# A change to a kernel

A Trainium2 kernel in raw Bass. Each change is traced through the code before it is run; then its result is given, and at the end why.

## The inputs

From the reference program:

~~~python
kernel_name = 'mk_adj_preln_d2_adj_r2_8e2663'
~~~

The reference program's inputs, by name, type and shape:

~~~text
x: float32 [128, 128, 128]
adj: float32 [128, 128]
L0_gnn_W1: float32 [128, 128]
L0_gnn_b1: float32 [128]
L0_gnn_W2: float32 [128, 128]
L0_gnn_b2: float32 [128]
L1_gnn_Wg0: float32 [128, 128]
L1_gnn_bg0: float32 [128]
L1_gnn_Wg1: float32 [128, 128]
L1_gnn_bg1: float32 [128]
L1_gnn_Wih: float32 [4, 512, 128]
L1_gnn_Whh: float32 [4, 512, 128]
L1_gnn_bih: float32 [4, 512]
L1_gnn_bhh: float32 [4, 512]
~~~

## The kernel

This version passes the check below. Parts that the changes do not touch are left out, as marked.

~~~python
from contextlib import ExitStack
import concourse.bass as bass
from concourse import mybir
F32 = mybir.dt.float32
F16 = mybir.dt.float16
I32 = mybir.dt.int32
ALU = mybir.AluOpType
ACT = mybir.ActivationFunctionType
AX_X = mybir.AxisListType.X
N = 128
NB = 128
CB = 4
CW = CB * N
GROUP = 4
GROUPS = NB // (CB * GROUP)
EARLY = (GROUPS - 1) * GROUP * CB
SKIPS = 4
GATES = 4
EPS = 1e-5
LOAD_PARTS = 8
STEPS = N - 2
STATS_FROM, STATS_SINGLE = 20, 42
UNROLL = 2
STARTS = (0, UNROLL, STATS_FROM, STATS_SINGLE, 64, 84, 106, STEPS)
STRETCHES = [(first, end, first, 0 if first < STATS_FROM else 2 if first < STATS_SINGLE else 1)
             for first, end in zip(STARTS[:-1], STARTS[1:])]
assert sum((end - first) * stats for first, end, _, stats in STRETCHES) == NB
SHIFTS = 12
LOCAL_PASSES = 2
HALF = N // 2
CELL_MARGIN = 0.02
PIVOT_OPS = 4
REFINEMENTS = 4
CLOSE = 2e-6
DEFLATED = 3.4e-7
BIG = 1e18
TINY = 1e-30
GATE_BLOCK = (0, 2, 1, 3)
GATE_FUNC = (ACT.Sigmoid, ACT.Tanh, ACT.Sigmoid, ACT.Sigmoid)
I_, G_, F_, O_ = range(4)
LSTM_BATCHES = {1: 4, 2: 8, 3: 8, 4: 16}
LO_SCALE = 2048.0
WEIGHT_TOP = 2.0 ** 14
EXPONENT_BITS = 0x7F800000
SPLIT_BLOCKS = 2 * (SKIPS - 1) * GATES
SPLIT = SPLIT_BLOCKS * N
def gates_of(step):
    return [I_, G_, F_, O_] if step > 0 else [I_, G_, O_]
def lstm_plan():
    plan, units, gates, prods = {}, 0, 0, 0
    for p in range(1, SKIPS + 1):
        iters = NB // LSTM_BATCHES[p] // 2
        per_gates = 2 * sum(len(gates_of(s)) for s in range(p))
        per_prods = 2 * (p - 1)
        plan[p] = dict(iters=iters, units0=units, gates0=gates, prods0=prods,
                       units=2 * p, gates=per_gates, prods=per_prods)
        units += iters * 2 * p
        gates += iters * per_gates
        prods += iters * per_prods
    return plan, units
PLAN, UNITS = lstm_plan()
def unit_offsets(stream, step):
    gates = sum(2 * len(gates_of(s)) for s in range(step)) + stream * len(gates_of(step))
    prods = 2 * (step - 1) + stream if step > 0 else 0
    return 2 * step + stream, gates, prods
def build_program(nc, x, adj, W1, b1, W2, b2, Wg0, bg0, Wg1, bg1, Wih, Whh, bih, bhh, out):
    with ExitStack() as ctx:
        def sb(name, shape):
            return ctx.enter_context(nc.sbuf_tensor(name, shape, F32))
        def sem(name):
            return ctx.enter_context(nc.semaphore(name))
        X = sb("X", [N, NB * N])
        H = sb("H", [N, NB * N])
        gate_weights = sb("gate_weights", [N, GATES * N])
        split_weights = ctx.enter_context(nc.sbuf_tensor("split_weights", [N, 3 * SPLIT], F16))
        w_hi, w_lo, w_hi_small = (split_weights[:, i * SPLIT:(i + 1) * SPLIT] for i in range(3))
        ident16 = ctx.enter_context(nc.sbuf_tensor("ident16", [N, 2 * N], F16))
        ident = sb("ident", [N, N + 2])
        ones = sb("ones", [N, N])
        below = sb("below", [N, N])
        adj_s = sb("adj_s", [N, N])
        adj_T = sb("adj_T", [N, N])
        U = sb("U", [N, N])
        U_T = sb("U_T", [N, N])
        w1, w2 = sb("w1", [N, N]), sb("w2", [N, N])
        wg0, wg1 = sb("wg0", [N, N]), sb("wg1", [N, N])
        bias_rows = sb("bias_rows", [20, N])
        bias_rows2 = sb("bias_rows2", [16, N])
        bias_cols = sb("bias_cols", [N, 20])
        b1_col, b2_col, bg0_col, bg1_col = (bias_cols[:, i:i + 1] for i in range(16, 20))
        b2_row, bg1_row = sb("b2_row", [N, N]), sb("bg1_row", [N, N])
        bg0_term = sb("bg0_term", [N, N])
        ln_stats = sb("ln_stats", [N, 6 * NB])
        ln_mean2, ln_var = sb("ln_mean2", [N, NB]), sb("ln_var", [N, NB])
        ln_scale, ln_shift = sb("ln_scale", [N, NB]), sb("ln_shift", [N, NB])
        small = sb("small", [N, 32])
        sign_tmp = sb("sign_tmp", [N, 64])
        const_cols = sb("const_cols", [N, 4])
        small_cols = sb("small_cols", [N, 5])
        e_pair, below_now = small_cols[:, 0:2], small_cols[:, 2:3]
        e_diag, e_now = e_pair[:, 0:1], e_pair[:, 1:2]
        neg_e2_old, neg_e2_new = small_cols[:, 3:4], small_cols[:, 4:5]
        tiny_col, eps_col, row_index = (const_cols[:, i:i + 1] for i in range(3))
        shift_index = sb("shift_index", [N, SHIFTS])
        col_index = sb("col_index", [N, N])
        work = sb("work", [N, 12 * CW])
        taken = [0]
        def tile(width=N):
            taken[0] += width
            assert taken[0] <= 12 * CW
            return work[:, taken[0] - width:taken[0]]
        lap, AX, B, Q_T, scratch = tile(), tile(N + 1), tile(), tile(), tile()
        A, x_col = AX[:, 0:N], AX[:, N:N + 1]
        next_row, Z, x_diag, e_next = tile(), tile(), tile(), tile(1)
        d_row, e_row, neg_e2 = tile(), tile(), tile()
        pivots = tile(N * SHIFTS)
        recips, shifts, counts = tile(2 * SHIFTS), tile(SHIFTS), tile(SHIFTS)
        neg_shifts, pivot_now, pivot_sum = tile(SHIFTS), tile(SHIFTS), tile(SHIFTS)
        d_less_lam, q_fwd, q_bwd, r_fwd, r_bwd = tile(), tile(), tile(), tile(), tile()
        Y, Y_T, LU, E = tile(), tile(), tile(), tile()
        pivots_v = pivots.rearrange("p (k s) -> p k s", s=SHIFTS)
        def slot(i):
            return work[:, i * CW:(i + 1) * CW]
        ln_slot = [slot(j) for j in range(GROUP)]
        slot_a = [slot(GROUP + j) for j in range(GROUP)]
        slot_b = [slot(2 * GROUP + j) for j in range(GROUP)]
        gate_slot = [[slot(6 * a + g) for g in range(4)] for a in range(2)]
        c_slot = [slot(6 * a + 4) for a in range(2)]
        h_slot = [slot(6 * a + 5).bitcast(F16) for a in range(2)]
        def tanh_slot(a, p):
            return slot(6 * a + 5) if p == 1 else gate_slot[a][G_]
        w_max, w_max2, w_root, w_power, w_scale, w_descale = (sign_tmp[:, i:i + 1] for i in range(52, 58))
        Xv = X[:, :].rearrange("p (b d) -> p b d", d=N)
        H16 = H[:, :].bitcast(F16)
        Hv = H16.rearrange("p (b k t) -> p b k t", k=2, t=N)
        staged_weights = H[:, 0:2 * SKIPS * GATES * N].rearrange("p (m c) -> p m c", c=N)
        used_blocks = [m for m in range(2 * SKIPS * GATES) if not SKIPS * GATES <= m < SKIPS * GATES + GATES]
        N_BLOCKS = len(used_blocks)
        scaled_weights = H[:, NB * N - SPLIT:]
        squares = H[:, 2 * SKIPS * GATES * N:2 * SKIPS * GATES * N + SPLIT]
        bank = [ctx.enter_context(nc.psum_tensor(f"bank{i}", [N, 512], F32)) for i in range(8)]
        p_x, p_row, p_prod, p_q = (bank[i][:, 0:N] for i in range(4))
        v_col = small[:, 14:15]
        p_norm2, p_alpha, p_diag = bank[2][:, N:N + 1], bank[4][:, 0:1], bank[5][:, 0:1]
        small_loaded, weights_loaded, x_loaded = sem("small_loaded"), sem("weights_loaded"), sem("x_loaded")
        stored, consts = sem("stored"), sem("consts")
        degree_psum, degree_ready, degree_root = sem("degree_psum"), sem("degree_ready"), sem("degree_root")
        inv_root_ready, inv_root_row = sem("inv_root_ready"), sem("inv_root_row")
        half_lap_ready, half_lap_T = sem("half_lap_ready"), sem("half_lap_T")
        setup_pe, setup_step = sem("setup_pe"), sem("setup_step")
        blocks_turned, blocks_copied = sem("blocks_turned"), sem("blocks_copied")
        dve_step = sem("dve_step")
        a_ready, x_col_ready, x_diag_ready = sem("a_ready"), sem("x_col_ready"), sem("x_diag_ready")
        e_next_ready, next_row_psum, next_row_ready = sem("e_next_ready"), sem("next_row_psum"), sem("next_row_ready")
        prod_ready, norm_ready, v_ready, tv_ready = sem("prod_ready"), sem("norm_ready"), sem("v_ready"), sem("tv_ready")
        bv_ready, vq_ready, q_ready = sem("bv_ready"), sem("vq_ready"), sem("q_ready")
        ln_var_ready, ln_std_ready, ln_scales, ln1_done = sem("ln_var_ready"), sem("ln_std_ready"), sem("ln_scales"), sem("ln1_done")
        radius_ready, radius_row, diag_psum, pivot_step = sem("radius_ready"), sem("radius_row"), sem("diag_psum"), sem("pivot_step")
        alpha_psum, columns_ready = sem("alpha_psum"), sem("columns_ready")
        alpha_ready, index_sum_ready, index_ready = sem("alpha_ready"), sem("index_sum_ready"), sem("index_ready")
        tri_ready, tri_rows = sem("tri_ready"), sem("tri_rows")
        fwd_pivot, bwd_pivot, fwd_recip, bwd_recip = sem("fwd_pivot"), sem("bwd_pivot"), sem("fwd_recip"), sem("bwd_recip")
        fwd_nonzero, bwd_nonzero = sem("fwd_nonzero"), sem("bwd_nonzero")
        y_norm2, y_norm, y_ready, y_turned, y_copied = sem("y_norm2"), sem("y_norm"), sem("y_ready"), sem("y_turned"), sem("y_copied")
        qy_psum, u_ready, ut_ready = sem("qy_psum"), sem("u_ready"), sem("ut_ready")
        lu_psum, lu_ready, gram_psum, rayleigh_psum = sem("lu_psum"), sem("lu_ready"), sem("gram_psum"), sem("rayleigh_psum")
        lam_ready, lam_row, e_ready, correction_psum = sem("lam_ready"), sem("lam_row"), sem("e_ready"), sem("correction_psum")
        signed_ready, signed_turned, vectors_ready = sem("signed_ready"), sem("signed_turned"), sem("vectors_ready")
        ln_slot_ready, agg_psum, agg_ready = sem("ln_slot_ready"), sem("agg_psum"), sem("agg_ready")
        hidden_psum, hidden_ready, mlp_psum, mlp_ready = sem("hidden_psum"), sem("hidden_ready"), sem("mlp_psum"), sem("mlp_ready")
        back_psum, x1_ready, ln2_ready = sem("back_psum"), sem("x1_ready"), sem("ln2_ready")
        stats_ready = sem("stats_ready")
        z_psum, z_ready, g0_psum, g0_biased, g0_ready = sem("z_psum"), sem("z_ready"), sem("g0_psum"), sem("g0_biased"), sem("g0_ready")
        g1_psum, g1_ready, mix_psum, state_ready = sem("g1_psum"), sem("g1_ready"), sem("mix_psum"), sem("state_ready")
        gate_psum, gate_ready, c_ready, tanh_ready = sem("gate_psum"), sem("gate_ready"), sem("c_ready"), sem("tanh_ready")
        h_ready, cell_prod, product_ready, hi_ready = sem("h_ready"), sem("cell_prod"), sem("product_ready"), sem("hi_ready")
        squares_ready, w_max_ready, w_max_row, w_max2_ready = sem("squares_ready"), sem("w_max_ready"), sem("w_max_row"), sem("w_max2_ready")
        w_root_ready, w_scale_ready, weights_scaled, weights_split = sem("w_root_ready"), sem("w_scale_ready"), sem("weights_scaled"), sem("weights_split")
        h_turned, result_ready = sem("h_turned"), sem("result_ready")
        GATES_AHEAD, H_AHEAD, STATES_AHEAD, X1_AHEAD = 8, 2, GROUP, GROUP
        def rows4(a):
            return a.rearrange("p (b d) -> p b d", d=N)
        def windows(p, b0, step, part):
            return Hv[:, bass.ds(b0, LSTM_BATCHES[p]), part, step:step + p * (N // p - 1) + 1:p]
        def unit(t, p):
            nb, nw = LSTM_BATCHES[p], N // p
            return t[:, 0:nb * nw].rearrange("p (b w) -> p b w", w=nw)
        block = ctx.enter_context(nc.Block())
        @block.sync
        def _(sp):
            sp.dma_start(adj_s[:, :], adj).then_inc(small_loaded, 16)
            for i, a in enumerate((b1, b2, bg0, bg1)):
                sp.dma_start(bias_rows[16 + i:17 + i, :], a.rearrange("(o c) -> o c", o=1)).then_inc(weights_loaded, 16)
            sp.dma_start(bias_rows[0:16, :], bih.rearrange("p (g r) -> (p g) r", r=N)).then_inc(weights_loaded, 16)
            sp.dma_start(bias_rows2[:, :], bhh.rearrange("p (g r) -> (p g) r", r=N)).then_inc(weights_loaded, 16)
            for t, a in ((w1, W1), (w2, W2), (wg0, Wg0), (wg1, Wg1)):
                sp.dma_start(t[:, :], a).then_inc(weights_loaded, 16)
            sp.dma_start(staged_weights[:, 0:16, :], Wih.rearrange("p (g r) c -> r (p g) c", r=N)).then_inc(weights_loaded, 16)
            sp.dma_start(staged_weights[:, 16:32, :], Whh.rearrange("p (g r) c -> r (p g) c", r=N)).then_inc(weights_loaded, 16)
            part = NB // LOAD_PARTS
            for q in range(LOAD_PARTS):
                sp.dma_start(Xv[:, q * part:(q + 1) * part, :],
                             x[q * part:(q + 1) * part].rearrange("b n d -> n b d")).then_inc(x_loaded, 16)
            with sp.Fori(0, NB // CB) as c:
# ... lines 205 to 208 left out
        WEIGHT_LOADS = 16 * 12
        @block.gpsimd
        def _(gp):
# ... lines 212 to 216 left out
            pool.memset(below[:, :], 1.0).then_inc(consts, 1)
            pool.iota(shift_index[:, :], [[1, SHIFTS]], base=1, channel_multiplier=0,
                      allow_small_or_imprecise_dtypes=True).then_inc(consts, 1)
            pool.iota(col_index[:, :], [[1, N]], base=0, channel_multiplier=0,
# ... lines 221 to 229 left out
            pool.tensor_copy(ident16[:, 0:N], ident[:, 0:N]).then_inc(consts, 1)
            pool.tensor_scalar(ident16[:, N:2 * N], ident[:, 0:N], 1.0 / LO_SCALE, None, ALU.mult).then_inc(consts, 1)
            gp.wait_ge(weights_loaded, WEIGHT_LOADS)
            half, first, per = SPLIT // 2, GATES * N, SKIPS * GATES * N
# ... lines 234 to 239 left out
            pool.tensor_tensor(w_lo, scaled_weights, w_hi, ALU.subtract).then_inc(weights_split, 1)
            pool.tensor_scalar(w_hi_small, w_hi, 1.0 / LO_SCALE, None, ALU.mult).then_inc(weights_split, 1)
            gp.wait_ge(ln1_done, NB)
            gp.wait_ge(vectors_ready, 1)
# ... lines 244 to 250 left out
        def _(act):
            A_ = nc.scalar
# ... lines 253 to 256 left out
            def reflect_act(k, w):
                act.wait_ge(x_col_ready, k + 1)
                A_.activation(x_diag[:, w:N], ident[:, w:N], ACT.Copy, scale=x_col).then_inc(x_diag_ready, 1)
                A_.copy(e_pair, ident[:, bass.ds(k, 2)]).then_inc(columns_ready, 1)
                A_.copy(below_now, below[:, bass.ds(k + 1, 1)]).then_inc(columns_ready, 1)
                act.wait_ge(prod_ready, k + 1)
                A_.activation(small[:, 10:11], p_norm2, ACT.Sqrt, bias=tiny_col).then_inc(norm_ready, 1)
                act.wait_ge(next_row_psum, k + 1)
                A_.copy(next_row[:, w:N], p_row[:, w:N]).then_inc(next_row_ready, 1)
                A_.copy(e_next, ident[:, bass.ds(k + 2, 1)]).then_inc(e_next_ready, 1)
# ... lines 267 to 270 left out
            def ln_std(b0, b1):
                A_.activation(ln_var[:, b0:b1], ln_var[:, b0:b1], ACT.Sqrt, bias=eps_col, scale=1.0 / N).then_inc(ln_std_ready, 1)
# ... lines 273 to 307 left out
            def first_layer(g):
                for j in range(GROUP):
                    act.wait_ge(agg_psum, g * GROUP + (j + 1))
                    A_.copy(slot_a[j], bank[j][:, :]).then_inc(agg_ready, 1)
                for j in range(GROUP):
                    act.wait_ge(hidden_psum, g * GROUP + (j + 1))
                    A_.activation(slot_b[j], bank[4 + j][:, :], ACT.Relu, bias=b1_col).then_inc(hidden_ready, 1)
# ... lines 315 to 320 left out
            def normalise(g, j):
                for b in range(CB):
                    at = g * (GROUP * CB) + (j * CB + b)
                    last = A_.activation(ln_slot[j][:, b * N:(b + 1) * N], X[:, bass.ds(at * N, N)], ACT.Relu,
                                         bias=ln_shift[:, bass.ds(at, 1)], scale=ln_scale[:, bass.ds(at, 1)])
                last.then_inc(ln2_ready, 1)
            def second_layer(g, more):
                for j in range(GROUP):
                    act.wait_ge(g0_biased, g * GROUP + (j + 1))
                    A_.activation(slot_b[j], slot_b[j], ACT.Relu).then_inc(g0_ready, 1)
                if more:
                    for j in range(GROUP):
                        act.wait_ge(z_psum, g * GROUP + (j + 1))
                        normalise(g + 1, j)
                for j in range(GROUP):
                    act.wait_ge(mix_psum, g * GROUP + (j + 1))
                    A_.activation(H[:, bass.ds(g * (GROUP * CW) + j * CW, CW)], bank[4 + j][:, :], ACT.Relu).then_inc(state_ready, 1)
# ... lines 338 to 347 left out
            for p in range(1, SKIPS + 1):
                L = PLAN[p]
# ... lines 350 to 363 left out
                    def tanh_c(a, s):
                        u, _, _ = unit_offsets(a, s)
                        act.wait_ge(c_ready, it * L['units'] + (L['units0'] + u + 1))
                        A_.activation(unit(tanh_slot(a, p), p), unit(c_slot[a], p), ACT.Tanh).then_inc(tanh_ready, 1)
# ... lines 368 to 378 left out
        def _(pe):
            T = nc.tensor
            def mm(dst, lhsT, rhs, **kw):
                return T.matmul(dst, lhsT, rhs, start=kw.get("start", True), stop=kw.get("stop", True))
            pe.wait_ge(small_loaded, 16)
            pe.wait_ge(consts, 10)
# ... lines 385 to 451 left out
            def per_batch(dst, src, rhs):
                for b in range(CB):
                    last = mm(dst[:, b * N:(b + 1) * N], src[:, b * N:(b + 1) * N], rhs)
                return last
            pe.wait_ge(vectors_ready, 1)
            with pe.Fori(0, GROUPS) as g:
                def nth(j):
                    return g * GROUP + (j + 1)
                for j in range(GROUP):
                    pe.wait_ge(ln_slot_ready, nth(j))
# ... lines 462 to 472 left out
            with pe.Fori(0, GROUPS) as g:
                def nth(j):
                    return g * GROUP + (j + 1)
                for j in range(GROUP):
                    pe.wait_ge(ln2_ready, nth(j))
# ... lines 478 to 488 left out
            def high_passes(dst, m, hi, first):
                mm(dst, w_lo[:, m * N:(m + 1) * N], hi, start=first, stop=False)
                return mm(dst, w_hi[:, m * N:(m + 1) * N], hi, start=False, stop=False)
            def low_pass(dst, m, lo, last):
                return mm(dst, w_hi_small[:, m * N:(m + 1) * N], lo, start=False, stop=last)
            pe.wait_ge(weights_split, 3)
            pe.wait_ge(consts, 12)
# ... lines 496 to 533 left out
            def turn_back(c, j, read):
                if read is not None:
                    pe.wait_ge(result_ready, read)
                for b in range(CB):
                    at = c * (2 * CB) + (j * CB + b)
                    dst = bank[j][:, b * N:(b + 1) * N]
                    mm(dst, H16[:, bass.ds(at * (2 * N), N)], ident16[:, 0:N], stop=False)
                    last = mm(dst, H16[:, bass.ds(at * (2 * N) + N, N)], ident16[:, N:2 * N], start=False)
                last.then_inc(h_turned, 1)
            pe.wait_ge(h_ready, UNITS - PLAN[SKIPS]['units'] + H_AHEAD)
            pe.wait_ge(gate_ready, PLAN[SKIPS]['gates0'] + PLAN[SKIPS]['iters'] * PLAN[SKIPS]['gates'] + GATES_AHEAD)
            for j in range(2):
                turn_back(0, j, None)
            with pe.Fori(1, NB // CB // 2) as c:
                for j in range(2):
                    turn_back(c, j, c * 2 + (j - 1))
        @block.vector
        def _(dve):
            V = nc.vector
            done = [0]
            def then(ins):
                done[0] += 1
                ins.then_inc(dve_step, 1)
                dve.wait_ge(dve_step, done[0])
            def c(i):
                return small[:, i:i + 1]
            def stt(dst, in0, scalar, in1, op0, op1):
                return V.scalar_tensor_tensor(dst, in0, scalar, in1, op0, op1)
            def diagonal(dst, src):
                return V.tensor_tensor_reduce(scratch, src, ident[:, 0:N], 1.0, 0.0, ALU.mult, ALU.add, dst)
            dve.wait_ge(small_loaded, 16)
            dve.wait_ge(consts, 10)
# ... lines 566 to 569 left out
            then(V.tensor_tensor(c(0), c(2), bank[0][:, 0:1], ALU.add))
            then(V.tensor_scalar(c(1), c(0), 0.0, None, ALU.is_gt))
            then(stt(c(2), c(1), -1.0, c(0), ALU.mult, ALU.add))
            V.tensor_scalar(c(3), c(2), 1.0, None, ALU.add).then_inc(degree_ready, 1)
            dve.wait_ge(degree_root, 1)
            then(V.reciprocal(c(5), c(4)))
            then(V.tensor_tensor(c(7), c(5), c(5), ALU.mult))
            then(stt(c(8), c(7), -0.5, c(3), ALU.mult, ALU.mult))
# ... lines 578 to 588 left out
            then(V.tensor_tensor(Z, lap, ident[:, 0:N], ALU.subtract))
            then(stt(scratch, Z, -1.0, Z, ALU.mult, ALU.max))
            V.tensor_reduce(c(22), scratch, AX_X, ALU.add).then_inc(radius_ready, 1)
            dve.wait_ge(radius_row, 1)
            then(V.tensor_reduce(c(23), bank[6][:, 0:N], AX_X, ALU.max))
            then(V.tensor_scalar(c(24), c(23), 1.0001, 1e-3, ALU.mult, ALU.add))
            then(V.tensor_scalar(low, c(24), -1.0, 1.0, ALU.mult, ALU.add))
            then(V.tensor_scalar(cell, c(24), 2.0 / (N * SHIFTS), None, ALU.mult))
            then(V.tensor_scalar(width, cell, float(SHIFTS), None, ALU.mult))
            then(V.tensor_scalar(tmp, row_index, width, low, ALU.mult, ALU.add))
            then(V.tensor_scalar(shifts, shift_index[:, :], cell, tmp, ALU.mult, ALU.add))
            then(V.tensor_scalar(neg_shifts, shifts, -1.0, None, ALU.mult))
            then(V.memset(pivot_now, 1.0))
            then(V.memset(counts, 0.0))
# ... lines 603 to 607 left out
            V.tensor_copy(Q_T, ident[:, 0:N]).then_inc(q_ready, 1)
            before, OPS = done[0], 13
            sgn, neg_abs, sigma, nonzero = c(11), c(12), c(10), c(13)
            alpha, beta, nden, rden, ntau, tv_col, bv = c(15), c(16), c(17), c(18), c(19), c(20), c(21)
            next_v, next_b = c(8), c(9)
            def reflect(k, w, stats, with_pivot, first_stats):
                step = [0]
                def ops(ins):
                    step[0] += 1
                    ins.then_inc(dve_step, 1)
                def after(n):
                    dve.wait_ge(dve_step, k * OPS + (before + n))
                def statistics(i):
                    b = k * stats + (i + first_stats)
                    V.bn_stats(ln_stats[:, bass.ds(b * 6, 6)], X[:, bass.ds(b * N, N)])
                def pivot_op(n):
                    return k * PIVOT_OPS + (n - PIVOT_OPS)
                if with_pivot:
                    V.reciprocal(recips[:, 0:SHIFTS], pivot_now).then_inc(pivot_step, 1)
                if stats > 0:
                    statistics(0)
                if with_pivot:
                    dve.wait_ge(pivot_step, pivot_op(1))
                    stt(pivot_sum, recips[:, 0:SHIFTS], neg_e2_old, neg_shifts, ALU.mult, ALU.add).then_inc(pivot_step, 1)
                if stats > 1:
                    statistics(1)
# ... lines 634 to 636 left out
                dve.wait_ge(alpha_ready, k + 1)
                ops(stt(neg_abs, alpha, -1.0, alpha, ALU.mult, ALU.min))
                ops(V.tensor_scalar(sgn, alpha, 0.0, 2.0, ALU.is_ge, ALU.mult))
                if with_pivot:
                    dve.wait_ge(pivot_step, pivot_op(2))
                    V.tensor_scalar(pivot_now, pivot_sum, p_diag, TINY, ALU.add, ALU.add).then_inc(pivot_step, 1)
                    after(2)
                    V.tensor_copy(neg_e2_old, neg_e2_new).then_inc(pivot_step, 1)
# ... lines 645 to 650 left out
                after(3)
                ops(V.reciprocal(rden, nden))
                after(4)
                stt(v_col, e_now, beta, x_col, ALU.mult, ALU.add).then_inc(v_ready, 1)
# ... lines 655 to 663 left out
                ops(stt(next_v, alpha, beta, below_now, ALU.add, ALU.mult))
                ops(V.tensor_scalar(neg_e2_new, p_norm2, -1.0, -TINY, ALU.mult, ALU.add))
                after(10)
                V.tensor_tensor_reduce(scratch[:, w:N], B[:, w:N], p_x[:, w:N], ntau, 0.0, ALU.mult, ALU.add, bv).then_inc(bv_ready, 1)
# ... lines 668 to 677 left out
            for first, end, w, stats in STRETCHES:
# ... lines 679 to 683 left out
                stats_before += (end - first) * stats
            done[0] = before + STEPS * OPS
            dve.wait_ge(a_ready, STEPS + 1)
            V.tensor_tensor(x_diag, ident[:, 0:N], A, ALU.mult).then_inc(tri_ready, 1)
            V.tensor_tensor(Z, ident[:, 1:N + 1], A, ALU.mult).then_inc(tri_ready, 1)
            def ln_variance(b0, b1):
                def half(i):
                    return ln_stats[:, 6 * b0 + i:6 * (b1 - 1) + i + 1:6]
                var, mean2 = ln_var[:, b0:b1], ln_mean2[:, b0:b1]
                then(V.tensor_tensor(var, half(1), half(4), ALU.subtract))
                then(stt(var, var, N / 4.0, var, ALU.mult, ALU.mult))
                then(V.tensor_tensor(var, var, half(2), ALU.add))
                then(V.tensor_tensor(mean2, half(1), half(4), ALU.add))
                V.tensor_tensor(var, var, half(5), ALU.add).then_inc(ln_var_ready, 1)
            def ln_factors(n, b0, b1):
                dve.wait_ge(ln_std_ready, n)
                V.reciprocal(ln_scale[:, b0:b1], ln_var[:, b0:b1]).then_inc(ln_scales, 1)
                dve.wait_ge(ln_scales, 2 * n - 1)
                stt(ln_shift[:, b0:b1], ln_mean2[:, b0:b1], -0.5, ln_scale[:, b0:b1], ALU.mult, ALU.mult).then_inc(ln_scales, 1)
            ln_variance(0, NB)
            dve.wait_ge(tri_rows, 2)
            then(V.tensor_copy(d_row, p_x))
            then(V.tensor_copy(e_row, p_row))
            ln_factors(1, 0, NB)
            dve.wait_ge(weights_loaded, WEIGHT_LOADS)
            V.tensor_tensor(bias_rows[0:16, :], bias_rows[0:16, :], bias_rows2[:, :], ALU.add).then_inc(setup_step, 1)
            dve.wait_ge(squares_ready, 2)
            V.tensor_reduce(w_max, squares, AX_X, ALU.max).then_inc(w_max_ready, 1)
            dve.wait_ge(w_max_row, 1)
            then(V.tensor_reduce(w_max2, p_q, AX_X, ALU.max))
            V.tensor_scalar(w_max2, w_max2, TINY, None, ALU.max).then_inc(w_max2_ready, 1)
            dve.wait_ge(w_root_ready, 1)
            then(V.tensor_scalar(w_power.bitcast(I32), w_root.bitcast(I32), EXPONENT_BITS, None, ALU.bitwise_and))
            then(V.tensor_scalar(w_descale, w_power, 1.0 / WEIGHT_TOP, None, ALU.mult))
            V.reciprocal(w_scale, w_descale).then_inc(w_scale_ready, 1)
            then(stt(scratch, e_row, -1.0, e_row, ALU.mult, ALU.mult))
            then(V.tensor_scalar(neg_e2, scratch, 1e-30, None, ALU.subtract))
            for j in range(STEPS - 1, N):
                then(V.reciprocal(recips[:, 0:SHIFTS], pivot_now))
                then(stt(pivot_sum, recips[:, 0:SHIFTS], neg_e2[:, j - 1:j], neg_shifts, ALU.mult, ALU.add))
                then(V.tensor_scalar(pivot_now, pivot_sum, d_row[:, j:j + 1], TINY, ALU.add, ALU.add))
                then(stt(counts, pivot_now, 0.0, counts, ALU.is_lt, ALU.add))
            def nonzero_pivot(pivot):
                return V.tensor_scalar(pivot, pivot, TINY, None, ALU.add)
            def count_negative(ps, go):
                all_shifts = shifts.unsqueeze(1).to_broadcast([N, HALF, SHIFTS])
                V.tensor_tensor(pivots_v[:, 0:HALF, :], d_row[:, 0:HALF].unsqueeze(2).to_broadcast([N, HALF, SHIFTS]),
                                all_shifts, ALU.subtract).then_inc(fwd_pivot, 1)
                V.tensor_tensor(pivots_v[:, HALF:N, :], d_row[:, HALF:N].unsqueeze(2).to_broadcast([N, HALF, SHIFTS]),
                                all_shifts, ALU.subtract).then_inc(bwd_pivot, 1)
                for k in range(1, HALF):
                    q = N - 1 - k
                    dve.wait_ge(fwd_pivot, ps * HALF + k)
                    nonzero_pivot(pivots_v[:, k - 1, :]).then_inc(fwd_nonzero, 1)
                    dve.wait_ge(bwd_pivot, ps * HALF + k)
                    nonzero_pivot(pivots_v[:, q + 1, :]).then_inc(bwd_nonzero, 1)
                    dve.wait_ge(fwd_nonzero, ps * (HALF - 1) + k)
                    V.reciprocal(recips[:, 0:SHIFTS], pivots_v[:, k - 1, :]).then_inc(fwd_recip, 1)
                    dve.wait_ge(bwd_nonzero, ps * (HALF - 1) + k)
                    V.reciprocal(recips[:, SHIFTS:2 * SHIFTS], pivots_v[:, q + 1, :]).then_inc(bwd_recip, 1)
                    dve.wait_ge(fwd_recip, ps * (HALF - 1) + k)
                    stt(pivots_v[:, k, :], recips[:, 0:SHIFTS], neg_e2[:, k - 1:k], pivots_v[:, k, :],
                        ALU.mult, ALU.add).then_inc(fwd_pivot, 1)
                    dve.wait_ge(bwd_recip, ps * (HALF - 1) + k)
                    stt(pivots_v[:, q, :], recips[:, SHIFTS:2 * SHIFTS], neg_e2[:, q:q + 1], pivots_v[:, q, :],
                        ALU.mult, ALU.add).then_inc(bwd_pivot, 1)
                dve.wait_ge(fwd_pivot, ps * HALF + HALF)
                dve.wait_ge(bwd_pivot, ps * HALF + HALF)
                go(nonzero_pivot(pivots_v[:, HALF - 1, :]))
                go(V.reciprocal(recips[:, 0:SHIFTS], pivots_v[:, HALF - 1, :]))
                go(stt(pivots_v[:, HALF, :], recips[:, 0:SHIFTS], neg_e2[:, HALF - 1:HALF], pivots_v[:, HALF, :],
                       ALU.mult, ALU.add))
                go(V.tensor_scalar(pivots, pivots, 0.0, None, ALU.is_lt))
                go(V.tensor_reduce(counts, pivots.rearrange("p (k s) -> p s k", s=SHIFTS), AX_X, ALU.add))
            then(V.tensor_tensor(pivots.rearrange("p (s j) -> p s j", s=SHIFTS),
                                 col_index[:, :].unsqueeze(1).to_broadcast([N, SHIFTS, N]),
                                 counts.unsqueeze(2).to_broadcast([N, SHIFTS, N]), ALU.is_ge))
            V.tensor_reduce(B, pivots.rearrange("p (s j) -> p j s", s=SHIFTS), AX_X, ALU.add).then_inc(index_sum_ready, 1)
            dve.wait_ge(index_ready, 1)
            then(stt(tmp, bank[2][:, 0:1], cell, low, ALU.mult, ALU.add))
            then(stt(low, cell, -CELL_MARGIN, tmp, ALU.mult, ALU.add))
            then(V.tensor_scalar(width, cell, 1.0 + 2 * CELL_MARGIN, None, ALU.mult))
            pass0, PASS_OPS = done[0], 12
            with dve.Fori(0, LOCAL_PASSES) as ps:
                step = [0]
                def then_pass(ins):
                    step[0] += 1
                    ins.then_inc(dve_step, 1)
                    dve.wait_ge(dve_step, ps * PASS_OPS + (pass0 + step[0]))
                then_pass(V.tensor_scalar(cell, width, 1.0 / (SHIFTS + 1), None, ALU.mult))
                then_pass(V.tensor_scalar(shifts, shift_index[:, :], cell, low, ALU.mult, ALU.add))
                count_negative(ps, then_pass)
                then_pass(V.tensor_scalar(shifts, counts, row_index, None, ALU.is_le))
                then_pass(V.tensor_reduce(below_count, shifts, AX_X, ALU.add))
                then_pass(stt(tmp, below_count, cell, low, ALU.mult, ALU.add))
                then_pass(V.tensor_copy(low, tmp))
                then_pass(V.tensor_copy(width, cell))
                assert step[0] == PASS_OPS
            done[0] = pass0 + LOCAL_PASSES * PASS_OPS
            lam = c(28)
            then(stt(lam, width, 0.5, low, ALU.mult, ALU.add))
            then(V.tensor_scalar(d_less_lam, d_row, lam, None, ALU.subtract))
            V.tensor_copy(q_fwd[:, 0:1], d_less_lam[:, 0:1]).then_inc(fwd_pivot, 1)
            V.tensor_copy(q_bwd[:, N - 1:N], d_less_lam[:, N - 1:N]).then_inc(bwd_pivot, 1)
            pivots0, recips0 = LOCAL_PASSES * HALF, LOCAL_PASSES * (HALF - 1)
            for k in range(1, N):
                q = N - 1 - k
                dve.wait_ge(fwd_pivot, pivots0 + k)
                nonzero_pivot(q_fwd[:, k - 1:k]).then_inc(fwd_nonzero, 1)
                dve.wait_ge(bwd_pivot, pivots0 + k)
                nonzero_pivot(q_bwd[:, q + 1:q + 2]).then_inc(bwd_nonzero, 1)
                dve.wait_ge(fwd_nonzero, recips0 + k)
                V.reciprocal(r_fwd[:, k - 1:k], q_fwd[:, k - 1:k]).then_inc(fwd_recip, 1)
                dve.wait_ge(bwd_nonzero, recips0 + k)
                V.reciprocal(r_bwd[:, q + 1:q + 2], q_bwd[:, q + 1:q + 2]).then_inc(bwd_recip, 1)
                dve.wait_ge(fwd_recip, recips0 + k)
                stt(q_fwd[:, k:k + 1], r_fwd[:, k - 1:k], neg_e2[:, k - 1:k], d_less_lam[:, k:k + 1],
                    ALU.mult, ALU.add).then_inc(fwd_pivot, 1)
                dve.wait_ge(bwd_recip, recips0 + k)
                stt(q_bwd[:, q:q + 1], r_bwd[:, q + 1:q + 2], neg_e2[:, q:q + 1], d_less_lam[:, q:q + 1],
                    ALU.mult, ALU.add).then_inc(bwd_pivot, 1)
            dve.wait_ge(fwd_pivot, pivots0 + N)
            dve.wait_ge(bwd_pivot, pivots0 + N)
            twist = x_diag
            then(V.tensor_tensor(scratch, q_fwd, q_bwd, ALU.add))
            then(V.tensor_tensor(twist, scratch, d_less_lam, ALU.subtract))
            then(stt(scratch, twist, -1.0, twist, ALU.mult, ALU.max))
            then(V.tensor_reduce(tmp, scratch, AX_X, ALU.min))
            then(V.tensor_scalar(twist, scratch, tmp, None, ALU.is_le))
            ratio_up, ratio_down = Z, B
            then(V.memset(ratio_up[:, 0:1], 0.0))
            then(V.memset(ratio_down[:, N - 1:N], 0.0))
            then(stt(ratio_up[:, 1:N], r_bwd[:, 1:N], -1.0, e_row[:, 0:N - 1], ALU.mult, ALU.mult))
            then(stt(ratio_down[:, 0:N - 1], r_fwd[:, 0:N - 1], -1.0, e_row[:, 0:N - 1], ALU.mult, ALU.mult))
            then(V.tensor_scalar(ratio_up, ratio_up, BIG, -BIG, ALU.min, ALU.max))
            then(V.tensor_scalar(ratio_down, ratio_down, BIG, -BIG, ALU.min, ALU.max))
            then(V.tensor_tensor_scan(q_fwd, ratio_up, twist, 0.0, ALU.mult, ALU.add))
            then(V.tensor_tensor_scan(q_bwd[:, ::-1], ratio_down[:, ::-1], twist[:, ::-1], 0.0, ALU.mult, ALU.add))
            then(V.tensor_tensor(scratch, q_fwd, q_bwd, ALU.add))
            then(V.tensor_tensor(Z, scratch, twist, ALU.subtract))
            V.tensor_tensor_reduce(scratch, Z, Z, 1.0, 0.0, ALU.mult, ALU.add, c(30)).then_inc(y_norm2, 1)
            dve.wait_ge(y_norm, 1)
            then(V.reciprocal(tmp, c(31)))
            V.tensor_scalar(Y_T, Z, tmp, None, ALU.mult).then_inc(y_ready, 1)
            dve.wait_ge(y_turned, 1)
            V.tensor_copy(Y, p_x).then_inc(y_copied, 1)
            def s(a, b):
                return sign_tmp[:, a:b]
            ends, deflated, tmp7 = s(0, 7), s(8, 15), s(16, 23)
            e8, e4, e2, left, left2 = s(24, 32), s(32, 36), s(36, 38), s(38, 39), s(39, 41)
            quarter, t2, half, t1, whole, final, sign = s(41, 43), s(43, 45), s(45, 47), s(47, 48), s(48, 49), s(49, 50), s(50, 51)
            dve.wait_ge(y_ready, 1)
            then(V.tensor_scalar(tmp7, e_row[:, 15:N - 1:16], 0.0, 2.0, ALU.is_ge, ALU.mult))
            then(V.tensor_scalar(deflated, tmp7, -1.0, None, ALU.add))
            then(V.tensor_tensor(tmp7, deflated, Y_T[:, 16:N:16], ALU.mult))
            then(V.tensor_tensor(ends, tmp7, Y_T[:, 15:N - 1:16], ALU.add))
            then(V.tensor_tensor(tmp7, ends, e_row[:, 15:N - 1:16], ALU.mult))
            then(stt(deflated, tmp7, -1.0, tmp7, ALU.mult, ALU.max))
            then(V.tensor_scalar(deflated, deflated, DEFLATED, None, ALU.is_le))
            then(V.tensor_tensor(scratch, Y_T, Y_T, ALU.mult))
            then(V.tensor_reduce(e8, scratch.rearrange("p (b c) -> p b c", b=8), AX_X, ALU.add))
            then(V.tensor_reduce(e4, e8.rearrange("p (b c) -> p b c", b=4), AX_X, ALU.add))
            then(V.tensor_reduce(e2, e4.rearrange("p (b c) -> p b c", b=2), AX_X, ALU.add))
            then(V.tensor_tensor(left, e2[:, 0:1], e2[:, 1:2], ALU.is_ge))
            then(V.tensor_tensor(left2, e4[:, 0:4:2], e4[:, 1:4:2], ALU.is_ge))
            def choose(dst, tmp_, flag, yes, no):
                then(V.tensor_tensor(tmp_, yes, no, ALU.subtract))
                then(V.tensor_tensor(dst, tmp_, flag, ALU.mult))
                then(V.tensor_tensor(dst, dst, no, ALU.add))
# ... lines 853 to 856 left out
            then(V.tensor_scalar(t1, final, 0.0, -2.0, ALU.is_ge, ALU.mult))
            then(V.tensor_scalar(sign, t1, 1.0, None, ALU.add))
            dve.wait_ge(qy_psum, 2)
            V.tensor_copy(U[:, :], p_row).then_inc(u_ready, 1)
            V.tensor_copy(U_T[:, :], p_prod).then_inc(ut_ready, 1)
            refine0, REFINE_OPS = done[0], 14
            with dve.Fori(0, REFINEMENTS) as r:
                step = [0]
                def then_refine(ins):
                    step[0] += 1
                    ins.then_inc(dve_step, 1)
                    dve.wait_ge(dve_step, r * REFINE_OPS + (refine0 + step[0]))
# ... lines 869 to 873 left out
                then_refine(stt(R, p_x, -1.0, ident[:, 0:N], ALU.mult, ALU.add))
                then_refine(V.reciprocal(c(2), c(0)))
                dve.wait_ge(rayleigh_psum, r + 1)
                then_refine(diagonal(c(1), p_prod))
# ... lines 878 to 881 left out
                dve.wait_ge(lam_ready, r + 1)
                then_refine(V.tensor_scalar(gap, p_q, lam_col, None, ALU.subtract))
                then_refine(stt(scratch, gap, -1.0, gap, ALU.mult, ALU.max))
                then_refine(V.tensor_scalar(scratch, scratch, CLOSE, None, ALU.is_le))
                then_refine(V.tensor_tensor(gap, gap, scratch, ALU.add))
                then_refine(V.reciprocal(d_less_lam, gap))
                then_refine(V.tensor_tensor(B, B, d_less_lam, ALU.mult))
                then_refine(stt(gap, R, 0.5, B, ALU.mult, ALU.subtract))
                then_refine(V.tensor_tensor(gap, gap, scratch, ALU.mult))
# ... lines 891 to 895 left out
                assert step[0] == REFINE_OPS
            done[0] = refine0 + REFINEMENTS * REFINE_OPS
            dve.wait_ge(ut_ready, REFINEMENTS + 1)
            V.tensor_scalar(U_T[:, :], U_T[:, :], sign, None, ALU.mult).then_inc(signed_ready, 1)
            dve.wait_ge(signed_turned, 1)
            V.tensor_copy(U[:, :], p_x).then_inc(vectors_ready, 1)
            dve.wait_ge(setup_step, 6)
            def per_row(t):
                return t[:, :].unsqueeze(1).to_broadcast([N, CB, N])
            def add_b2(g):
                for j in range(GROUP):
                    dve.wait_ge(mlp_psum, g * GROUP + (j + 1))
                    V.tensor_tensor(rows4(slot_a[j]), rows4(bank[j][:, :]), per_row(b2_row), ALU.add).then_inc(mlp_ready, 1)
            def add_residual(g):
                for j in range(GROUP):
                    chunk = X[:, bass.ds(g * (GROUP * CW) + j * CW, CW)]
                    dve.wait_ge(back_psum, g * GROUP + (j + 1))
                    V.tensor_tensor(chunk, chunk, bank[4 + j][:, :], ALU.add).then_inc(x1_ready, 1)
                    dve.wait_ge(x1_ready, g * GROUP + (j + 1 + X1_AHEAD))
                    dve.wait_ge(x_loaded, 16 * LOAD_PARTS)
                    for b in range(CB):
                        at = g * (GROUP * CB) + (j * CB + b)
                        last = V.bn_stats(ln_stats[:, bass.ds(at * 6, 6)], X[:, bass.ds(at * N, N)])
                last.then_inc(stats_ready, 1)
# ... lines 920 to 929 left out
            def second_layer_sums(g):
                for j in range(GROUP):
                    dve.wait_ge(z_psum, g * GROUP + (j + 1))
                    V.tensor_copy(slot_a[j], bank[j][:, :]).then_inc(z_ready, 1)
                for j in range(GROUP):
                    dve.wait_ge(g0_psum, g * GROUP + (j + 1))
                    V.tensor_tensor(rows4(slot_b[j]), rows4(bank[4 + j][:, :]), per_row(bg0_term), ALU.add).then_inc(g0_biased, 1)
                for j in range(GROUP):
                    dve.wait_ge(g1_psum, g * GROUP + (j + 1))
                    V.tensor_tensor(rows4(slot_a[j]), rows4(bank[j][:, :]), per_row(bg1_row), ALU.add).then_inc(g1_ready, 1)
# ... lines 940 to 943 left out
            for p in range(1, SKIPS + 1):
                L, nb = PLAN[p], LSTM_BATCHES[p]
                with dve.Fori(0, L['iters']) as it:
                    def cell_state(a, s_):
# ... lines 948 to 952 left out
                        if s_ == 0:
                            V.tensor_tensor(c_, i_, g_, ALU.mult).then_inc(c_ready, 1)
                            return
                        V.tensor_tensor(i_, i_, g_, ALU.mult).then_inc(cell_prod, 1)
                        dve.wait_ge(gate_ready, it * L['gates'] + (gates0 + 3))
# ... lines 958 to 960 left out
                    def hidden_state(a, s_):
# ... lines 962 to 970 left out
                        dve.wait_ge(product_ready, it * L['units'] + (L['units0'] + u + 1 + H_AHEAD))
                        V.tensor_scalar(hi, product, 1.0 / LO_SCALE, None, ALU.mult).then_inc(hi_ready, 1)
                        dve.wait_ge(hi_ready, it * L['units'] + (L['units0'] + u + 1))
                        stt(lo, hi, -LO_SCALE, product, ALU.mult, ALU.add).then_inc(h_ready, 1)
# ... lines 975 to 989 left out
_INS = ['x', 'adj', 'L0_gnn_W1', 'L0_gnn_b1', 'L0_gnn_W2', 'L0_gnn_b2', 'L1_gnn_Wg0', 'L1_gnn_bg0', 'L1_gnn_Wg1',
        'L1_gnn_bg1', 'L1_gnn_Wih', 'L1_gnn_Whh', 'L1_gnn_bih', 'L1_gnn_bhh']
_OUTS = [((NB, N, N), 'float32')]
def kernel(**inputs):
# ... lines 994 to 999 left out
    for name in _INS:
        a = _np.ascontiguousarray(inputs[name])
        arrays[f"in_{name}_dram"] = a
        args.append(nc.dram_tensor(f"in_{name}_dram", a.shape, _mybir.dt.from_np(a.dtype), kind="ExternalInput").ap())
    for i, (shape, dtype) in enumerate(_OUTS):
        dt = _mybir.dt.from_np(_np.dtype(dtype))
        args.append(nc.dram_tensor(f"out_{i}_dram", shape, dt, kind="ExternalOutput").ap())
    build_program(nc, *args)
    r = _run(nc, [arrays], core_ids=[0])
    return r.results[0]["out_0_dram"]
~~~

## The check

Each version is built for the chip and then run in the instruction-level simulator with its race detector on. The run must end, and the outputs must be finite and agree with the reference within bounds. A version can fail by a data race, a semaphore race, a deadlock, NaN or inf, wrong values, a read of memory that it has not written, or a refusal by the build. The simulator fills memory that was never written with NaN and refuses most reads of bytes that still belong to an earlier tile.

## Change 1, to the kernel above

~~~diff
--- before.py
+++ after.py
@@ -35,6 +35,7 @@
 DEFLATED = 3.4e-7
 BIG = 1e18
 TINY = 1e-30
+HUGE = 1e30
 GATE_BLOCK = (0, 2, 1, 3)
 GATE_FUNC = (ACT.Sigmoid, ACT.Tanh, ACT.Sigmoid, ACT.Sigmoid)
 I_, G_, F_, O_ = range(4)
@@ -116,7 +117,8 @@
         pivots = tile(N * SHIFTS)
         recips, shifts, counts = tile(2 * SHIFTS), tile(SHIFTS), tile(SHIFTS)
         neg_shifts, pivot_now, pivot_sum = tile(SHIFTS), tile(SHIFTS), tile(SHIFTS)
-        d_less_lam, q_fwd, q_bwd, r_fwd, r_bwd = tile(), tile(), tile(), tile(), tile()
+        d_less_lam, q_both, r_both = tile(), tile(2 * N), tile(2 * N)
+        q_fwd, q_bwd, r_fwd, r_bwd = q_both[:, 0:N], q_both[:, N:2 * N], r_both[:, 0:N], r_both[:, N:2 * N]
         Y, Y_T, LU, E = tile(), tile(), tile(), tile()
         pivots_v = pivots.rearrange("p (k s) -> p k s", s=SHIFTS)
         def slot(i):
@@ -160,7 +162,6 @@
         alpha_ready, index_sum_ready, index_ready = sem("alpha_ready"), sem("index_sum_ready"), sem("index_ready")
         tri_ready, tri_rows = sem("tri_ready"), sem("tri_rows")
         fwd_pivot, bwd_pivot, fwd_recip, bwd_recip = sem("fwd_pivot"), sem("bwd_pivot"), sem("fwd_recip"), sem("bwd_recip")
-        fwd_nonzero, bwd_nonzero = sem("fwd_nonzero"), sem("bwd_nonzero")
         y_norm2, y_norm, y_ready, y_turned, y_copied = sem("y_norm2"), sem("y_norm"), sem("y_ready"), sem("y_turned"), sem("y_copied")
         qy_psum, u_ready, ut_ready = sem("qy_psum"), sem("u_ready"), sem("ut_ready")
         lu_psum, lu_ready, gram_psum, rayleigh_psum = sem("lu_psum"), sem("lu_ready"), sem("gram_psum"), sem("rayleigh_psum")
@@ -723,8 +724,6 @@
                 then(stt(pivot_sum, recips[:, 0:SHIFTS], neg_e2[:, j - 1:j], neg_shifts, ALU.mult, ALU.add))
                 then(V.tensor_scalar(pivot_now, pivot_sum, d_row[:, j:j + 1], TINY, ALU.add, ALU.add))
                 then(stt(counts, pivot_now, 0.0, counts, ALU.is_lt, ALU.add))
-            def nonzero_pivot(pivot):
-                return V.tensor_scalar(pivot, pivot, TINY, None, ALU.add)
             def count_negative(ps, go):
                 all_shifts = shifts.unsqueeze(1).to_broadcast([N, HALF, SHIFTS])
                 V.tensor_tensor(pivots_v[:, 0:HALF, :], d_row[:, 0:HALF].unsqueeze(2).to_broadcast([N, HALF, SHIFTS]),
@@ -734,12 +733,8 @@
                 for k in range(1, HALF):
                     q = N - 1 - k
                     dve.wait_ge(fwd_pivot, ps * HALF + k)
-                    nonzero_pivot(pivots_v[:, k - 1, :]).then_inc(fwd_nonzero, 1)
+                    V.reciprocal(recips[:, 0:SHIFTS], pivots_v[:, k - 1, :]).then_inc(fwd_recip, 1)
                     dve.wait_ge(bwd_pivot, ps * HALF + k)
-                    nonzero_pivot(pivots_v[:, q + 1, :]).then_inc(bwd_nonzero, 1)
-                    dve.wait_ge(fwd_nonzero, ps * (HALF - 1) + k)
-                    V.reciprocal(recips[:, 0:SHIFTS], pivots_v[:, k - 1, :]).then_inc(fwd_recip, 1)
-                    dve.wait_ge(bwd_nonzero, ps * (HALF - 1) + k)
                     V.reciprocal(recips[:, SHIFTS:2 * SHIFTS], pivots_v[:, q + 1, :]).then_inc(bwd_recip, 1)
                     dve.wait_ge(fwd_recip, ps * (HALF - 1) + k)
                     stt(pivots_v[:, k, :], recips[:, 0:SHIFTS], neg_e2[:, k - 1:k], pivots_v[:, k, :],
@@ -749,7 +744,6 @@
                         ALU.mult, ALU.add).then_inc(bwd_pivot, 1)
                 dve.wait_ge(fwd_pivot, ps * HALF + HALF)
                 dve.wait_ge(bwd_pivot, ps * HALF + HALF)
-                go(nonzero_pivot(pivots_v[:, HALF - 1, :]))
                 go(V.reciprocal(recips[:, 0:SHIFTS], pivots_v[:, HALF - 1, :]))
                 go(stt(pivots_v[:, HALF, :], recips[:, 0:SHIFTS], neg_e2[:, HALF - 1:HALF], pivots_v[:, HALF, :],
                        ALU.mult, ALU.add))
@@ -763,7 +757,7 @@
             then(stt(tmp, bank[2][:, 0:1], cell, low, ALU.mult, ALU.add))
             then(stt(low, cell, -CELL_MARGIN, tmp, ALU.mult, ALU.add))
             then(V.tensor_scalar(width, cell, 1.0 + 2 * CELL_MARGIN, None, ALU.mult))
-            pass0, PASS_OPS = done[0], 12
+            pass0, PASS_OPS = done[0], 11
             with dve.Fori(0, LOCAL_PASSES) as ps:
                 step = [0]
                 def then_pass(ins):
@@ -789,12 +783,8 @@
             for k in range(1, N):
                 q = N - 1 - k
                 dve.wait_ge(fwd_pivot, pivots0 + k)
-                nonzero_pivot(q_fwd[:, k - 1:k]).then_inc(fwd_nonzero, 1)
+                V.reciprocal(r_fwd[:, k - 1:k], q_fwd[:, k - 1:k]).then_inc(fwd_recip, 1)
                 dve.wait_ge(bwd_pivot, pivots0 + k)
-                nonzero_pivot(q_bwd[:, q + 1:q + 2]).then_inc(bwd_nonzero, 1)
-                dve.wait_ge(fwd_nonzero, recips0 + k)
-                V.reciprocal(r_fwd[:, k - 1:k], q_fwd[:, k - 1:k]).then_inc(fwd_recip, 1)
-                dve.wait_ge(bwd_nonzero, recips0 + k)
                 V.reciprocal(r_bwd[:, q + 1:q + 2], q_bwd[:, q + 1:q + 2]).then_inc(bwd_recip, 1)
                 dve.wait_ge(fwd_recip, recips0 + k)
                 stt(q_fwd[:, k:k + 1], r_fwd[:, k - 1:k], neg_e2[:, k - 1:k], d_less_lam[:, k:k + 1],
@@ -805,6 +795,8 @@
             dve.wait_ge(fwd_pivot, pivots0 + N)
             dve.wait_ge(bwd_pivot, pivots0 + N)
             twist = x_diag
+            then(V.tensor_scalar(q_both, q_both, HUGE, -HUGE, ALU.min, ALU.max))
+            then(V.tensor_scalar(r_both, r_both, HUGE, -HUGE, ALU.min, ALU.max))
             then(V.tensor_tensor(scratch, q_fwd, q_bwd, ALU.add))
             then(V.tensor_tensor(twist, scratch, d_less_lam, ALU.subtract))
             then(stt(scratch, twist, -1.0, twist, ALU.mult, ALU.max))
~~~

### Trace

1. The diff, in order.
- `HUGE = 1e30` is a new constant.
- `q_fwd, q_bwd, r_fwd, r_bwd` become halves of `q_both` and `r_both`, two 256-column tiles of `work`.
- Semaphores `fwd_nonzero` and `bwd_nonzero` go.
- The helper `nonzero_pivot` goes.
- In `count_negative`, the two in-place additions per k and their waits go, and the reciprocals follow the pivot waits directly.
- One `go(nonzero_pivot(...))` goes from the join at HALF.
- `PASS_OPS` goes from 12 to 11.
- The same removal is made in the twisted loop over `q_fwd`, `q_bwd`, `r_fwd`, `r_bwd`.
- Two `then(V.tensor_scalar(...))` clamps, over all of `q_both` and all of `r_both`, come before the twist sums.

2. Layout. Before, five tiles of 128 columns make 640. After, 128 + 256 + 256 = 640. `Y` and everything behind it keep their offsets, and the `taken[0]` assert sees the same total. `q_fwd` is `q_both` columns 0..127 and `q_bwd` is 128..255; `r_both` is cut the same way. The old and new names cover identical bytes. This closes.

3. Does `PASS_OPS = 11` match? In a pass: `cell` and `shifts` are 2. The `go` calls are reciprocal, stt, `is_lt`, reduce, 4 in all. Then `shifts`, `below_count`, `tmp`, `low`, `width` make 5. The sum is 11, so the assert holds. Pass 0 waits for pass0+1 to pass0+11, pass 1 for pass0+12 to pass0+22, and `done[0]` continues from pass0+22.

4. Are the `count_negative` orders intact? In pass 0 the setup ops bring `fwd_pivot` and `bwd_pivot` to 1.
- k=1: the reciprocal of row 0 waits for `fwd_pivot` 1 and that of row 127 for `bwd_pivot` 1. Each stt waits for its recip semaphore at 1 and raises its pivot semaphore to 2.
- k=32: the waits are 32, then recip 32, and the pivots reach 33.
- k=63: recip is 63 and the pivots reach 64, which the waits `ps * HALF + HALF` require.
- Pass 1 starts with pivots at 64 and recips at 63. Setup makes 65, k=1 waits for 64+1 and for 63+1.

The overwrite of `recips[:, 0:SHIFTS]` at k+1 follows the stt of k, because `fwd_pivot` k+1 is that stt's increment. The deleted waits guarded only the deleted additions. The Trainium skill's VectorE page says its DRAIN does not make a same-engine read-after-write safe; each remaining read has a completion wait. The join reciprocal follows both final pivot waits. This closes.

5. The twisted loop. `pivots0` is 128 and `recips0` is 126. The copies bring each pivot semaphore to 129, and k=1 waits for 129 and then recip 127. k=64 waits for 192 and recip 190. k=127 waits for 255 and recip 253, and leaves the pivots at 256... the value `pivots0 + N` is 128 + 128 = 256, so the end waits match. At k=127 both reciprocals have been waited for, so `r_both` writes are complete before its clamp.

6. Can a zero pivot now make NaN? `neg_e2` is -e² - 1e-30, never zero. A pivot of +0 gives reciprocal +inf, the product -inf, and the next pivot -inf. Its reciprocal is -0 and the product +0, so the recurrence goes on. In counting, 0 is not below 0 and -inf is, one negative for the pair, as with a TINY pivot. A difference of equal numbers rounds to +0, so the opposite sign, needed for inf minus inf at the join, has no ordinary source. An intermediate inf is possible only on an exact hit; whether one occurs depends on the data. In the twisted part the clamp to ±1e30 comes before `q_fwd + q_bwd`, so both infinities become finite there. For r, 1e30 is the old maximum 1/TINY. The arithmetic looks sound.

7. Who writes the bytes the clamps read? For `q_both`: `q_fwd[:, 0:1]` by the copy, columns 1..127 by k=1..127; `q_bwd` column 127 by the copy, columns 126..0 by k=1..127. All 256 columns are written. For `r_both`: the forward reciprocal writes `r_fwd[:, k - 1:k]`, k=1 column 0, k=64 column 63, k=127 column 126. Column 127 of `r_fwd` gets nothing. The backward one writes `r_bwd[:, q + 1:q + 2]`, q = 127-k: k=1 column 127, k=64 column 64, k=127 column 1. Column 0 of `r_bwd` gets nothing. In `r_both` these are the adjacent columns 127 and 128.

8. Does something else write columns 127 and 128 earlier? `work` is carved by `tile()` into disjoint ranges, and no earlier printed line names `r_fwd`, `r_bwd` or their range. The aliases through `slot(i)` (`ln_slot`, `slot_a`, `slot_b`, gate slots) are used after `vectors_ready`, which comes later on this queue. `scaled_weights` and `squares` lie in `H`, not in `work`. The printed Pool memset covers `below`. A few setup lines are left out; nothing printed points to a fill of `work`.

9. Did the kernel before read them? `ratio_up` reads `r_bwd[:, 1:N]` and `ratio_down` reads `r_fwd[:, 0:N - 1]`, exactly the written columns. So the two gaps were never touched. The new `V.tensor_scalar(r_both, r_both, HUGE, -HUGE, ...)` reads all 256 columns, the two gaps included. The result in those columns is not consumed afterwards by the printed twist lines, so values would not be spoiled, but the read itself is of never-written memory, which is filled with NaN.

10. Remaining points. Both clamps are single-source fp32 SBUF ops with two immediates, legal for VectorE, and exactly in place. `then` adds two to `done[0]`, and later waits derive from `done[0]` at build time. No printed wait uses the removed semaphores.

11. Weighing. Counts, order and the infinity handling close. The clamp on `r_both` reads `r_fwd[:, 127]` and `r_bwd[:, 0]`, which no printed line writes first, on every schedule. The forecast is a failure as a read of unwritten memory; infinity from an exact zero pivot ranks well below it.

Verdict before the run: it reads memory that it has not written, or goes out of bounds (chance of passing: 10 in 100).

### Result

The version read memory that it had not written, or went out of bounds.

~~~text
RuntimeError: Attempt to read data for sbuf tensor work (id: 39) accessed memory that's partially uninitialized
~~~

## Trying a fix

Steps 7 to 9 found this fault: the message's `work` is the tensor behind `r_both`, and its unwritten part is columns 127 and 128, `r_fwd[:, 127]` and `r_bwd[:, 0]`. A repair must keep the clamp to the written columns, 0 to 126 and 129 to 255.

~~~diff
--- before.py
+++ after.py
@@ -797,5 +797,6 @@
             twist = x_diag
             then(V.tensor_scalar(q_both, q_both, HUGE, -HUGE, ALU.min, ALU.max))
-            then(V.tensor_scalar(r_both, r_both, HUGE, -HUGE, ALU.min, ALU.max))
+            then(V.tensor_scalar(r_fwd[:, 0:N - 1], r_fwd[:, 0:N - 1], HUGE, -HUGE, ALU.min, ALU.max))
+            then(V.tensor_scalar(r_bwd[:, 1:N], r_bwd[:, 1:N], HUGE, -HUGE, ALU.min, ALU.max))
             then(V.tensor_tensor(scratch, q_fwd, q_bwd, ALU.add))
             then(V.tensor_tensor(twist, scratch, d_less_lam, ALU.subtract))
~~~

The two clamps read only columns that the 127 reciprocals of each direction wrote, and these are the ones `ratio_up` and `ratio_down` use. The `q_both` clamp stays, since all 256 of its columns are written. One more `then` shifts `done[0]` by one, and `refine0` follows it at build time. What remains is an infinity or NaN from an exact zero pivot; an unprinted dependence on the count is less likely. Chance of passing: 85 in 100.

The patched version passed the check.

The pass confirms that the clamp over `r_both` was the reader, since no other line changed; the patched version was not run on a chip. The patch cures the fault but gives up the single clamp over both halves. "A repair must keep the clamp to the written columns" is too strong: writing columns 127 and 128 before the joint clamp would also do.

## Why change 1 failed

The deciding rule, that a version can fail by a read of memory that it has not written, comes from the check; the message shows that for this VectorE clamp it holds even where the result is unused. Before the change the slices `r_bwd[:, 1:N]` and `r_fwd[:, 0:N - 1]` protected these lines. By the printed code a chip would clamp two stray values that the ratio lines never use, so only the checker objects here (not run).

The trace in hindsight. The forecast was right. Step 7 decided it by listing the written columns, and step 9 tied the gaps to the new clamp; the result settles step 8's doubt about an earlier fill, which rested partly on left-out setup lines. Step 6 is false at "1e30 is the old maximum 1/TINY": 1e30 is the old reciprocal at an exactly zero pivot, while a pivot near -1e-30 plus `TINY` could come closer to zero and give more. It is also too strict at "An intermediate inf is possible only on an exact hit": by fp32 range, a nonzero pivot of about 1e-39 would also have a reciprocal that overflows. Step 6's infinity doubt was ranked second; the patched version keeps that arithmetic and passed, which clears it for the inputs of the check only.

To carry over. When separate per-column operations are joined by one operation over a combined tile, list the columns that the loops write in each half and check the boundary columns, since the new span may cover ones that the old slices skipped.
